# A change to a kernel

A Trainium2 kernel in Tile. Each change is traced through the code before it is run; then its result is given, and at the end why.

## The inputs

The reference program's inputs, by name, type and shape:

~~~text
x: float32 [32, 128, 2048]
cond_128: float32 [32, 128]
fside_S_0: float32 [128]
L0_cond_W0: float32 [128, 128]
L0_cond_b0: float32 [128]
L0_cond_W1: float32 [128, 128]
L0_cond_b1: float32 [128]
L0_cond_W2: float32 [128, 8]
L0_cond_b2: float32 [8]
L0_cond_weight: float32 [8, 128, 128, 1]
L0_cond_bias_k: float32 [8, 128]
L0_ffn_W: float32 [2048, 2048]
L0_ffn_bias: float32 [2048]
L0_ffn_A: float32 [16, 16, 2048]
L0_ffn_Bf: float32 [16, 2048, 16]
L0_ffn_coeffs: float32 [16]
L0_ffn_scales: float32 [16]
L1_cond_weight: float32 [128, 32, 9]
L1_cond_c_weight: float32 [128, 128]
L1_ffn_up: float32 [16, 128, 512]
L1_ffn_down: float32 [16, 512, 128]
L1_ffn_perm: int32 [2048]
~~~

## The kernel

This version passes the check below. Parts that the changes do not touch are left out, as marked.

~~~python
from contextlib import ExitStack
import concourse.bass as bass
import concourse.tile as tile
from concourse import mybir
from concourse.masks import make_identity
from concourse._compat import with_exitstack
FP = mybir.dt.float32
I32 = mybir.dt.int32
AF = mybir.ActivationFunctionType
ALU = mybir.AluOpType
AX = mybir.AxisListType
PSUM = bass.MemoryType.PSUM
DRAM = bass.MemoryType.DRAM
P = 128
B = 32
L = 2048
QW = 512
KEXP = 8
GR = 4
GC = 32
TAPS = 9
NPH = 4
NK = 4
NM = QW // NK
NQ = QW // 2
NCH = L // P
NH = 16
MC = 4
GB = 4
NG = B // GB
GT = GB * P
SLOTS = 26
SMALLS = (
    ("cond", B), ("W0", P), ("b0", 1), ("W1", P), ("b1", 1), ("W2", KEXP), ("b2", KEXP),
    ("bias_k", KEXP), ("cw", GR * P), ("fside", GR),
)
ROUNDS = ("P1", "P2", "P6", "P7", "P5", "P3", "P4")
PAIRS = {
    "P1": (0, 1, 2, 3), "P2": (0, 1, 2, 3), "P6": (0, 1, 2, 3), "P7": (0, 1, 2, 3),
    "P5": (0, 1, 2, 3), "P3": (0, 1, 2, 3), "P4": (0,),
}
MORE = {"P6": (1,), "P7": (1, 2, 3), "P3": (1, 2, 3)}
MIXES = {
    "P1": (0, 0, 0, 0, 0, 0, 2, 5),
    "P2": (0, 2, 2, 2, 2, 2, 2, 2),
    "P6": (0, 2, 1, 2, 2, 2, 2, 2),
    "P7": (0, 2, 1, 2, 1, 2, 2, 1),
    "P5": (0, 1, 0, 1, 0, 1, 2, 2),
    "P3": (0, 2, 1, 2, 1, 2, 2, 2),
    "P4": (0,) * 8,
}
ENDS = ("P1", "P4")
EARLY = 2
@with_exitstack
def adaln_ffn_kernel(
    ctx: ExitStack,
    tc: tile.TileContext,
    x: bass.AP,
    xT: bass.AP,
    smalls: bass.AP,
    mixT: bass.AP,
    WT: bass.AP,
    fbias: bass.AP,
    A: bass.AP,
    BfT: bass.AP,
    coeffs: bass.AP,
    toep: bass.AP,
    ffw: bass.AP,
    perm: bass.AP,
    out: bass.AP,
):
    nc = tc.nc
    dram = ctx.enter_context(tc.tile_pool(name="dram", bufs=1, space=DRAM))
    const = ctx.enter_context(tc.tile_pool(name="const", bufs=1))
    agp = ctx.enter_context(tc.tile_pool(name="agp", bufs=2))
    big = ctx.enter_context(tc.tile_pool(name="big", bufs=SLOTS))
    psum = ctx.enter_context(tc.tile_pool(name="psum", bufs=1, space=PSUM))
    banks = [psum.tile([P, QW], FP, name=f"bank{i}", tag=f"bank{i}") for i in range(8)]
    def slot(name, shape=(P, L)):
        return big.tile(list(shape), FP, name=name, tag="s")
    def bank():
        return banks.pop(0)
    def done(*ps):
        banks.extend(ps)
    def halves(t):
        return [t[:, r * NQ : (r + 1) * NQ] for r in range(2)]
    def scratch(name, shape=(P, L)):
        return dram.tile(list(shape), FP, name=name, tag=name)
    hx_d = [scratch(f"hx_d{g}", (L, 2, GT)) for g in range(NG)]
    wb_d = {
        (kh, oh, kc): scratch(f"wb_d{kh}{oh}{kc}")
        for kh in range(2) for oh in range(2) for kc in range(4)
    }
    t2_d = {kc: scratch(f"t2_d{kc}") for kc in range(4)}
    w1_d = scratch("w1_d", (1, L))
    red_d = scratch("red_d", (P, L // GC))
    tw_d = scratch("tw_d")
    te_d = scratch("te_d", (P, KEXP * P))
    ag_d = [scratch(f"ag_d{i}") for i in range(B // NCH)]
    part_d = {
        (n, g): scratch(f"{n}_d{g}")
        for n in ("s1", "s2", "p1", "u1", "u2", "u3", "c00", "c01", "c10", "c11")
        for g in range(NG)
    }
    mix = const.tile([P, KEXP, P], FP, name="mix", tag="mix")
    att_bc = const.tile([P, B * KEXP], FP, name="att_bc", tag="att_bc")
    aggb = const.tile([P, B], FP, name="aggb", tag="aggb")
    ctxb = const.tile([P, GR, B], FP, name="ctxb", tag="ctxb")
    ctx34 = const.tile([P, GR, B], FP, name="ctx34", tag="ctx34")
    pos = const.tile([P, NH], I32, name="pos", tag="pos")
    row = const.tile([P, NH], I32, name="row", tag="row")
    orow = const.tile([P, NG, NH], I32, name="orow", tag="orow")
    wsc = const.tile([P, 2], FP, name="wsc", tag="wsc")
    cs = const.tile([P, 4], FP, name="cs", tag="cs")
    a_sb = [slot(f"a_sb{h}", (P, 4, 2, 2, P)) for h in range(2)]
    bf_sb = [slot(f"bf_sb{h}", (P, 2, 2, QW)) for h in range(2)]
    def a_load(h, k0, k1):
        nc.sync.dma_start(
            a_sb[h][:, k0:k1].rearrange("p k c t i -> p (k c t i)"),
            A[:, (4 * h + k0) * QW : (4 * h + k1) * QW],
        )
    def a_scale(h, k0, k1):
        for c in range(2):
            cols = a_sb[h][:, k0:k1, c]
            nc.vector.tensor_scalar(cols, cols, wsc[:, c : c + 1], None, ALU.mult)
    def b_load(h, q, o0=0, n=QW, eng=nc.sync):
        eng.dma_start(bf_sb[h][:, q, :, o0 : o0 + n], BfT[:, 2 * h + q, :, o0 : o0 + n])
    def warm_up():
        t = slot("warm", (P, QW))
        nc.vector.memset(t, 0.0)
        pw = bank()
        for n in (QW, QW, NQ):
            nc.tensor.matmul(pw[:, 0:n], lhsT=t[:, 0:P], rhs=t[:, 0:n], start=True, stop=True)
        done(pw)
    wsum = slot("wsum", (P, 2, 2, QW))
    def w_load(kh, oh, kc):
        t = slot(f"w_{kh}{oh}{kc}", (P, 2, 2, QW))
        nc.sync.dma_start(t.rearrange("p k o c -> p (k o c)"), WT[kh, oh, kc])
        return t
    def w_store(k, t, eng=nc.gpsimd):
        eng.dma_start(wb_d[k], t.rearrange("p k o c -> p (k o c)"))
    def w_make(k, t, between=lambda: None):
        kh, oh, kc = k
        for oi in range(2):
            for ki in range(2):
                pw = bank()
                n = QW // 2 if k == (0, 0, 0) and oi == 0 else QW
                for o0 in range(0, QW, n):
                    for c in range(2):
                        nc.tensor.matmul(
                            pw[:, o0 : o0 + n], lhsT=a_sb[kh][:, kc, c, ki],
                            rhs=bf_sb[oh][:, oi, c, o0 : o0 + n], start=(c == 0), stop=(c == 1),
                        )
                nc.vector.tensor_tensor(t[:, ki, oi], pw, t[:, ki, oi], ALU.add)
                done(pw)
                between()
        w_store(k, t)
    def a_combine(kh, tt):
        s = slot(f"sa_{kh}", (P, 4, 4, P))
        x11, x12, x21, x22 = (a_sb[kh][:, :, c, ki] for ki in range(2) for c in range(2))
        tt(s[:, 0], x21, x22, ALU.add)
        tt(s[:, 1], s[:, 0], x11, ALU.subtract)
        tt(s[:, 2], x11, x21, ALU.subtract)
        tt(s[:, 3], x12, s[:, 1], ALU.subtract)
        return {
            "P1": x11, "P2": x12, "P3": s[:, 3], "P4": x22,
            "P5": s[:, 0], "P6": s[:, 1], "P7": s[:, 2],
        }
    def b_combine(oh, tt):
        t = slot(f"tb_{oh}", (P, 4, QW))
        b11, b12, b21, b22 = (bf_sb[oh][:, oi, c] for c in range(2) for oi in range(2))
        parts = [
            (t[:, 0], b12, b11), (t[:, 1], b22, t[:, 0]), (t[:, 2], b22, b12), (t[:, 3], b21, t[:, 1])
        ]
        def part():
            if parts:
                tt(*parts.pop(0), ALU.subtract)
        return part, {
            "P1": b11, "P2": b21, "P3": b22, "P4": t[:, 3],
            "P5": t[:, 0], "P6": t[:, 1], "P7": t[:, 2],
        }
    def w_make_two(ks, ts, sa, tb):
        pxs, pys, pzs = ([bank() for _ in ks] for _ in range(3))
        def product(n, ps, first, last, ki, oi):
            for (_, _, kc), p, t in zip(ks, ps, ts):
                nc.tensor.matmul(
                    p, lhsT=sa[n][:, kc], rhs=tb[n], start=first, stop=last, skip_group_check=True
                )
                nc.vector.tensor_tensor(t[:, ki, oi], p, t[:, ki, oi], ALU.add)
        product("P1", pxs, True, False, 0, 0)
        product("P2", pzs, True, True, 0, 0)
        done(*pzs)
        product("P6", pxs, False, False, 0, 1)
        product("P5", pys, True, False, 1, 1)
        product("P7", pxs, False, False, 1, 1)
        product("P3", pys, False, True, 0, 1)
        done(*pys)
        product("P4", pxs, False, True, 1, 0)
        done(*pxs)
        for k, t in zip(ks, ts):
            w_store(k, t, nc.scalar)
    def row_sums(oh, t):
        for ki in range(2):
            nc.vector.tensor_tensor(wsum[:, oh], wsum[:, oh], t[:, ki], ALU.add)
    def inner_weights(name, ts, between=lambda kc: None):
        t1, t2, t4 = (slot(f"{name}_t{k}", (P, 4, QW)) for k in (1, 2, 4))
        tt = nc.gpsimd.tensor_tensor
        for kc, t in enumerate(ts):
            between(kc)
            b11, b12, b21, b22 = (t[:, ki, oi] for ki in range(2) for oi in range(2))
            tt(t1[:, kc], b12, b11, ALU.subtract)
            tt(t2[:, kc], b22, t1[:, kc], ALU.subtract)
            tt(t4[:, kc], b21, t2[:, kc], ALU.subtract)
        for t in ts:
            tt(t[:, 0, 1], t[:, 1, 1], t[:, 0, 1], ALU.subtract)
        return {
            "t4": t4,
            "P1": [t[:, 0, 0] for t in ts], "P2": [t[:, 1, 0] for t in ts],
            "P3": [t[:, 1, 1] for t in ts], "P7": [t[:, 0, 1] for t in ts],
            "P4": [t4[:, kc] for kc in range(4)], "P5": [t1[:, kc] for kc in range(4)],
            "P6": [t2[:, kc] for kc in range(4)],
        }
    def x_load(g, tp, kh):
        t = slot(f"xt_{g}{tp}{kh}", (P, 2, 2, QW))
        nc.sync.dma_start(t.rearrange("p k s c -> p (k s c)"), xT[g, tp, kh])
        return t
    def part_load(n, g, shape=(P, 2, 2, QW)):
        t = slot(f"{n}_{g}", shape)
        nc.sync.dma_start(t.rearrange("p k s c -> p (k s c)"), part_d[n, g])
        return t
    def part_store(n, g, t, eng=nc.gpsimd):
        eng.dma_start(part_d[n, g], t.rearrange("p k s c -> p (k s c)"))
    def pieces(out, a, b, op):
        for i in range(2):
            for j in range(2):
                nc.gpsimd.tensor_tensor(out[:, i, j], a[:, i, j], b[:, i, j], op)
    def outer_sums(g, ts):
        b, a, c = ts
        pieces(b, b, a, ALU.add)
        if g < EARLY:
            part_store("s1", g, b)
        pieces(a, b, c, ALU.subtract)
        part_store("s2", g, a)
        return a
    def x_loads(r, g):
        if g < EARLY and r in ("P6", "P5"):
            return [part_load("s2" if r == "P6" else "s1", g)]
        return {
            "P1": lambda: [x_load(g, 0, 0)],
            "P2": lambda: [x_load(g, 0, 1)],
            "P6": lambda: [x_load(g, 1, 0), x_load(g, 1, 1), x_load(g, 0, 0)],
            "P7": lambda: [x_load(g, 0, 0), x_load(g, 1, 0)],
            "P5": lambda: [x_load(g, 1, 0), x_load(g, 1, 1)],
            "P4": lambda: [x_load(g, 1, 1)],
            "P3": lambda: [x_load(g, 0, 1), part_load("s2", g)],
        }[r]()
    def x_combine(r, g, ts):
        a = ts[0]
        tt = nc.gpsimd.tensor_tensor
        if r == "P6" and len(ts) > 1:
            a = outer_sums(g, ts)
        if r in ("P7", "P5", "P3") and len(ts) > 1:
            pieces(a, a, ts[1], ALU.add if r == "P5" else ALU.subtract)
        xa[steps.index((r, g))] = a
        s = ss[steps.index((r, g))] = slot(f"s_{r}{g}", (P, 4, QW))
        a11, a12, a21, a22 = a[:, 0, 0], a[:, 1, 0], a[:, 0, 1], a[:, 1, 1]
        tt(s[:, 0], a21, a22, ALU.add)
# ... lines 268 to 270 left out
        return {
            "P1": a11, "P2": a12, "P3": s[:, 3], "P4": a22,
            "P5": s[:, 0], "P6": s[:, 1], "P7": s[:, 2],
        }
    xa, ss = {}, {}
    ADDED = {
        "P1": [(None, "p1")],
        "P2": [("p1", "c00")],
        "P6": [("p1", "u1")],
        "P7": [("u1", "u2")],
        "P5": [("u1", "u3"), ("u2", "c11")],
        "P4": [("u2", "c10")],
        "P3": [("u3", "c01")],
    }
    def multiply(r, g, lhs, rhs, olds, between):
        px, py, pz = bank(), bank(), bank()
        accs = olds if olds[0] is not None else [slot(f"m_{r}{g}", (P, 2, 2, QW))]
        fresh = set()
        def add(si, oi, ps):
            for acc in accs:
                to = acc[:, si, oi]
                if olds[0] is not None or (si, oi) in fresh:
                    nc.vector.tensor_tensor(to, ps, to, ALU.add)
                else:
                    nc.scalar.copy(to, ps)
            fresh.add((si, oi))
        def product(k, ps, first, last):
            for kc in range(4):
                nc.tensor.matmul(
                    ps, lhsT=lhs[k][:, bass.ts(kc, P)], rhs=rhs[k][kc],
                    start=first and kc == 0, stop=last and kc == 3, skip_group_check=True,
                )
# ... lines 303 to 314 left out
        between(3)
        product("P7", px, False, False)
        add(1, 1, px)
        between(4)
        product("P3", py, False, True)
        add(0, 1, py)
        done(py)
# ... lines 322 to 327 left out
    def third_weights(name, rhs):
        others, quarters = [], []
        for i, k in enumerate(("P2", "P4")):
            t = slot(f"{name}_q{i}", (P, 4, 2, NQ))
            q = {"P1": [], "P2": [], "P3": [], "P4": [], "P5": [], "P6": [], "P7": []}
            for kc in range(2):
                (r11, r12), (r21, r22) = (halves(rhs[k][2 * h + kc]) for h in range(2))
# ... lines 335 to 353 left out
    def in_pair(r, g):
        return g // 2 in PAIRS[r]
    rest = []
    def third_inputs(i, eng, later=False):
# ... lines 358 to 363 left out
        rest.append((t[:, 1], t[:, 0], x11, ALU.subtract))
        if not later:
            sums_rest(eng, 2)
        rest.append((t[:, 2], x11, x21, ALU.subtract))
# ... lines 368 to 370 left out
        return {
            "P1": x11, "P2": x12, "P3": t[:, 3], "P4": x22,
            "P5": t[:, 0], "P6": t[:, 1], "P7": t[:, 2],
        }
    def sums_rest(eng, n=4):
        for _ in range(min(n, len(rest))):
            eng.tensor_tensor(*rest.pop(0))
    def more_weights(name, rhs):
        quarters, ops = [], []
        for i, k in enumerate(("P3", "P7")):
            t = slot(f"{name}_v{i}", (P, 4, 2, NQ))
            q = {"P1": [], "P2": [], "P3": [], "P4": [], "P5": [], "P6": [], "P7": []}
            for kc in range(2):
                (r11, r12), (r21, r22) = (halves(rhs[k][2 * h + kc]) for h in range(2))
# ... lines 385 to 394 left out
    def more_inputs(i):
# ... lines 396 to 404 left out
        return {
            "P1": x11, "P2": x12, "P3": t[:, 3], "P4": x22,
            "P5": t[:, 0], "P6": t[:, 1], "P7": t[:, 2],
        }
    def in_more(r, g):
        return g // 2 in MORE.get(r, ())
    def multiply_more(r, g, lhs, rhs, accs, between, families):
        px, py = bank(), bank()
        fresh = accs[0] is None
        early = not fresh
        if fresh:
            accs = [slot(f"m_{r}{g}", (P, 2, 2, QW))]
# ... lines 417 to 423 left out
        def add(ps, *to):
            for si, oi in to:
                for acc in accs:
                    if (si, oi) in untouched:
                        untouched.remove((si, oi))
                        nc.scalar.copy(acc[:, si, oi], ps)
                    else:
                        nc.vector.tensor_tensor(acc[:, si, oi], ps, acc[:, si, oi], ALU.add)
        def product(k, ps, first, last):
            for kc in range(4):
                nc.tensor.matmul(
                    ps, lhsT=lhs[k][:, bass.ts(kc, P)], rhs=rhs[k][kc],
                    start=first and kc == 0, stop=last and kc == 3, skip_group_check=True,
                )
        def quarter(n, k):
            quarters, x = families[n]
            qs = sums[n]
            if k in ("P1", "P5", "P2"):
                qs[k] = bank()
            ps = qs[{"P6": "P1", "P7": "P1", "P4": "P1", "P3": "P5"}.get(k, k)]
            first, last = k in ("P1", "P2", "P5"), k in ("P2", "P3", "P4")
            for i, out in enumerate(halves(ps)):
                for kc in range(2):
# ... lines 447 to 452 left out
            b, h = {
                "P1": (0, 0), "P2": (0, 0), "P6": (0, 1), "P5": (1, 1), "P7": (1, 1),
                "P3": (0, 1), "P4": (1, 0),
            }[k]
            cols = slice(h * NQ, (h + 1) * NQ)
# ... lines 458 to 467 left out
        def quarters_of(*nks, now=True):
            if g % 2 and now:
                for n, k in nks:
                    quarter(n, k)
# ... lines 472 to 480 left out
        between(1)
        quarters_of((1, "P6"), (0, "P7"), now=early)
        product("P6", px, False, True)
        add(px, (0, 1), (1, 1), (1, 0))
        done(px)
        between(2)
        if g % 2 == 0:
# ... lines 488 to 494 left out
            return
        quarters_of((0, "P6"), (0, "P5"), (0, "P7"), now=fresh)
        quarters_of((1, "P6"), now=fresh)
        quarters_of((1, "P5"), (0, "P3"))
        between(3)
        quarters_of((1, "P7"), (0, "P4"))
        between(4)
        quarters_of((1, "P3"))
        between(5)
        quarters_of((1, "P4"))
# ... lines 505 to 511 left out
    def multiply_third(r, g, lhs, rhs, olds, between, quarters, sq):
        px, py = bank(), bank()
        accs = olds if olds[0] is not None else [slot(f"m_{r}{g}", (P, 2, 2, QW))]
        fresh = set()
        if sq:
            both = [held.pop(), accs]
        def add(si, oi, ps):
            for acc in accs:
                to = acc[:, si, oi]
                if olds[0] is not None or (si, oi) in fresh:
                    nc.vector.tensor_tensor(to, ps, to, ALU.add)
                else:
                    nc.scalar.copy(to, ps)
            fresh.add((si, oi))
        def product(k, ps, first, last):
            for kc in range(4):
                nc.tensor.matmul(
                    ps, lhsT=lhs[k][:, bass.ts(kc, P)], rhs=rhs[k][kc],
                    start=first and kc == 0, stop=last and kc == 3, skip_group_check=True,
                )
        def quarter(k, to):
            if k in ("P1", "P5", "P2"):
                qs[k] = bank()
            ps = qs[{"P6": "P1", "P7": "P1", "P4": "P1", "P3": "P5"}.get(k, k)]
            first, last = k in ("P1", "P2", "P5"), k in ("P2", "P3", "P4")
            for i, out in enumerate(halves(ps)):
                for kc in range(2):
# ... lines 539 to 552 left out
        turns = [
            (("P1", (0, 0)), ("P2", (0, 0))), (("P6", (0, 1)), ("P5", (1, 1))),
            (("P7", (1, 1)), ("P3", (0, 1))), (("P4", (1, 0)),),
        ]
        def turn(n, now):
            if sq and now:
                for k, to in turns[n]:
                    quarter(k, to)
        early = r not in ENDS and olds[0] is not None
        product("P1", px, True, False)
        add(0, 0, px)
# ... lines 564 to 574 left out
        turn(2, early)
        product("P3", py, False, True)
        add(0, 1, py)
        done(py)
        between(3)
        turn(3, early)
        product("P7", px, False, True)
        add(1, 1, px)
        add(1, 0, px)
        done(px)
        turn(0, not early)
        between(4)
        turn(1, not early)
        turn(2, not early)
        between(5)
        turn(3, not early)
        if not sq:
            held.append(accs)
            return
# ... lines 594 to 599 left out
    held, folds = [], []
    def outer_weights(r, kc):
        def get(d):
            t = slot(f"wo_{r}{kc}", (P, 2, 2, QW))
            nc.sync.dma_start(t.rearrange("p k o c -> p (k o c)"), d)
            return t
        def w(kh, oh):
            return wb_d[kh, oh, kc]
        srcs = {
            "P6": [w(1, 1), w(0, 1), w(0, 0)],
            "P7": [w(1, 1), w(0, 1)],
            "P5": [w(0, 1), w(0, 0)],
            "P4": [w(1, 0), t2_d[kc]],
            "P3": [w(1, 1)],
        }[r]
        ts = [get(d) for d in srcs]
        def combine():
            if len(ts) > 1:
                pieces(ts[0], ts[0], ts[1], ALU.subtract)
            if len(ts) > 2:
                pieces(ts[0], ts[0], ts[2], ALU.add)
                nc.gpsimd.dma_start(t2_d[kc], ts[0].rearrange("p k o c -> p (k o c)"))
            return ts[0]
# ... lines 623 to 625 left out
    def mixed_kernel(b, ks):
        if ks[0] == 0:
            ags[b] = agp.tile([P, P], FP, name=f"ags_{b}", tag="ag")
        ag = ags[b]
        for k in ks:
            att = att_bc[:, b * KEXP + k : b * KEXP + k + 1]
            if k == 0:
                nc.vector.tensor_scalar(ag, mix[:, 0], att, None, ALU.mult)
            else:
                nc.vector.scalar_tensor_tensor(ag, mix[:, k], att, ag, ALU.mult, ALU.add)
        if ks[-1] == KEXP - 1:
            nc.scalar.dma_start(ag_d[b // NCH][:, bass.ts(b % NCH, P)], ags.pop(b))
    def mix_loads(b):
        g, tp, s = b // GB, b % GB // 2, b % 2
        ag = agp.tile([P, P], FP, name=f"agl_{b}", tag="ag")
# ... lines 641 to 650 left out
    def mix_bias(b):
        xt = ins[b][1]
        for f in range(NPH):
            nc.gpsimd.tensor_tensor(xt[:, f], xt[:, f], late["fb"][:, f], ALU.add)
    def mix_begin(b):
        pms[b] = [bank() for f in range(NPH)]
        for f, pm in enumerate(pms[b]):
            nc.scalar.mul(pm, late["w1"][:, f], aggb[:, b : b + 1])
# ... lines 659 to 673 left out
    def store(c, o, h, t):
        g, j = c // 2, c % 2
        nc.sync.dma_start(
            hx_d[g][:, o, j * 2 * P : (j + 1) * 2 * P].rearrange(
                "(p h s) t -> p h s t", h=2, s=2 * NM // GC
            )[:, h],
            t.rearrange("p k s j r c -> p (k s) (j r c)"),
        )
    def rows_tile(name):
        return slot(name, (P, 2, NM // GC, 2, GR, GC))
    def rows(t, k, i, v):
        for r in range(2):
            nc.vector.transpose(
                t[:, k, :, :, 2 * i + r].rearrange("p s j c -> p j s c"),
                v[:, r].rearrange("p j (s c) -> p j s c", c=GC),
            )
# ... lines 690 to 735 left out
    def conv_product(ps, k, i, v, first, last):
        for r, (out, rhs) in enumerate(zip(halves(ps), halves(v))):
            w = late["tw"][:, k - 1] if 1 <= k <= 4 else late["te"][:, k // 5]
            nc.tensor.matmul(
                out, lhsT=w[:, 2 * i + r], rhs=rhs,
                start=first and r == 0, stop=last and r == 1, skip_group_check=True,
            )
    def biased(out, ps, c, i, bias, scale):
        for r in range(2):
            for j in range(2):
                part = slice((2 * r + j) * NM, (2 * r + j + 1) * NM)
                b = 2 * c + j
                nc.scalar.activation(
                    out[:, part], ps[:, part], AF.Identity,
                    bias=bias[:, 2 * i + r, b : b + 1], scale=scale,
                )
    def conv_tile(n):
        return late["cv"][:, n]
    def conv_begin(c, i):
        px, py = bank(), bank()
        v = va[c, i]
        conv_product(px, 1, i, v[:, 0], True, False)
        conv_product(py, 3, i, v[:, 2], True, False)
        q, s = conv_tile(0), conv_tile(1)
        biased(q, px, c, i, ctxb, 2.0)
        nc.scalar.mul(s, py, 2.0)
        open_[c, i] = px, py, q, s
    def conv_middle(c, i):
        px, py, q, s = open_[c, i]
        v = va[c, i]
        conv_product(px, 2, i, v[:, 1], False, False)
        conv_product(py, 4, i, v[:, 3], False, True)
        r = conv_tile(2)
        biased(r, py, c, i, ctxb, 2.0)
        nc.vector.tensor_tensor(q, q, px, ALU.subtract)
        nc.vector.tensor_tensor(s, s, py, ALU.subtract)
        nc.vector.tensor_tensor(v[:, 2], px, r, ALU.add)
        done(py)
        open_[c, i] = px, q, s, r
# ... lines 775 to 787 left out
    def conv_rows(c, i):
        if i == 0:
            hts[c] = [rows_tile(f"ht_{c}{h}") for h in range(2)]
        y = va.pop((c, i))
        for k in (1, 2, 3, 0):
            rows(hts[c][k // 2], k % 2, i, y[:, k].rearrange("p (r j m) -> p r j m", r=2, j=2))
        if i == 1:
            for h, t in enumerate(hts.pop(c)):
                store(c, 0, h, t)
    def stage(k, f):
        for c in range(B // 2):
            n = k - (8 * c - 21)
            if -2 <= n <= 9:
                f(c, n)
    def stage_first(c, n):
        if n in (-2, 1):
            mix_loads(2 * c + (n == 1))
        if n in (-1, 2):
            mix_bias(2 * c + (n == 2))
    def stage_second(c, n):
        if n in (6, 9):
            conv_middle(c, int(n == 9))
        if n in (5, 8):
            conv_inputs(c, int(n == 8), 1)
        if n in (0, 2):
            mix_begin(2 * c + n // 2)
    def stage_third(k):
        stage(k, third_products)
        stage(k, third_rest)
    def third_products(c, n):
        if n in (5, 8):
            conv_begin(c, int(n == 8))
        if n in (6, 9):
            conv_end(c, int(n == 9))
        if n in (0, 2):
            mix_work(2 * c + n // 2)
    def third_rest(c, n):
        if n in (6, 9):
            conv_rows(c, int(n == 9))
        if n == 3:
            residual_rows(c, 0, 0)
            residual_rows(c, 0, 1)
        if n in (4, 5, 7, 8):
            conv_inputs(c, int(n > 5), 2 * (n in (5, 8)))
        if n in (4, 5):
            residual_rows(c, 1, n - 4)
        if n == 8:
            xgs.pop(c)
    ws = []
    t_ring, gl_ring = [], []
    def rings():
        for i in range(3):
            t = slot(f"t_{i}", (P, 2, 2, GT))
            t_ring.extend(t[:, j] for j in range(2))
        for i in range(2):
            t = slot(f"gl_{i}", (P, MC, GT))
            gl_ring.extend(t[:, m] for m in range(MC))
    def gather(g, h, t):
        nc.gpsimd.indirect_dma_start(
            out=t.rearrange("p k t -> p (k t)"), out_offset=None,
            in_=hx_d[g].rearrange("l k t -> l (k t)"),
            in_offset=bass.IndirectOffsetOnAxis(ap=row[:, h : h + 1], axis=0),
        )
    def gather_two(k):
        for i in range(2):
            ts[k + i] = t_ring.pop(0)
            gather(*heads[k + i], ts[k + i])
    def ffn_up(g, h, t):
        gl = [gl_ring.pop(0) for m in range(MC)]
        w = ws[h // 2][:, h % 2]
        for m in range(MC):
            pu = bank()
            nc.tensor.matmul(
                pu, lhsT=w[:, m * P : (m + 1) * P], rhs=t[:, 0], start=True, stop=True
            )
            nc.scalar.activation(gl[m], pu, AF.Gelu)
            done(pu)
        return gl
# ... lines 866 to 881 left out
    def pair(k):
        t = slot(f"ws{k}", (P, 2, 8 * P))
        nc.sync.dma_start(t.rearrange("p h w -> p (h w)"), ffw[k])
        ws.append(t)
    def late_loads():
        late["cv"] = slot("cv", (P, NPH, QW))
        late["tw"] = slot("tw_l", (P, 4, GR, P))
        nc.sync.dma_start(late["tw"].rearrange("p k r c -> p (k r c)"), tw_d)
        late["w1"] = slot("w1", (P, NPH, QW))
        nc.sync.dma_start(late["w1"].rearrange("p f n -> p (f n)"), w1_d.to_broadcast([P, L]))
        late["fb"] = slot("fb", (P, NPH, QW))
        nc.sync.dma_start(
            late["fb"].rearrange("p f n -> p (f n)"), fbias.to_broadcast([P, L])
        )
# ... lines 896 to 898 left out
        def take(rows, cols):
            used[0] += cols
            return sm[0:rows, used[0] - cols : used[0]]
        cond_s, w0, b0s, w1, b1s, w2, b2s, bk, cw, fb = (take(P, n) for _, n in SMALLS)
        nc.scalar.dma_start(sm[:, 0 : used[0]], smalls)
        nc.scalar.dma_start(pos, perm)
        nc.scalar.dma_start(mix, mixT)
        h0, h1 = take(P, B), take(P, B)
        lg, ex, att = (take(B, KEXP) for _ in range(3))
        mx, su, rs = (take(B, 1) for _ in range(3))
        adiag = take(B, B * KEXP)
        ones = take(P, P)
        nc.gpsimd.memset(ones, 1.0)
        ident = take(B, B)
        make_identity(nc, ident)
        yield
        p0 = bank()
        nc.tensor.matmul(p0[:, :B], lhsT=w0, rhs=cond_s, start=True, stop=True)
        nc.scalar.activation(h0, p0[:, :B], AF.Gelu, bias=b0s)
        done(p0)
        yield
        p1 = bank()
        nc.tensor.matmul(p1[:, :B], lhsT=w1, rhs=h0, start=True, stop=True)
        nc.scalar.activation(h1, p1[:, :B], AF.Gelu, bias=b1s)
        done(p1)
        yield
        p2 = bank()
        nc.tensor.matmul(p2[:B, :KEXP], lhsT=h1, rhs=w2, start=True, stop=True)
        nc.vector.tensor_tensor(lg, p2[:B, :KEXP], b2s[0:B], ALU.add)
        done(p2)
        nc.vector.tensor_reduce(mx, lg, AX.X, ALU.max)
        nc.vector.tensor_scalar(lg, lg, mx, None, ALU.subtract)
        nc.scalar.activation(ex, lg, AF.Exp)
        nc.vector.tensor_reduce(su, ex, AX.X, ALU.add)
        nc.vector.reciprocal(rs, su)
        nc.vector.tensor_scalar(att, ex, rs, None, ALU.mult)
        nc.vector.tensor_tensor(
            adiag.rearrange("b (c k) -> b c k", k=KEXP),
            ident.unsqueeze(2).to_broadcast([B, B, KEXP]),
            att.unsqueeze(1).to_broadcast([B, B, KEXP]),
            ALU.mult,
        )
        yield
        p3 = bank()
        nc.tensor.matmul(p3[:, : B * KEXP], lhsT=ones[0:B], rhs=adiag, start=True, stop=True)
        nc.vector.tensor_copy(att_bc, p3[:, : B * KEXP])
        done(p3)
        yield
        while len(made) < 16:
            yield
        wsq = slot("wsq", (P, NPH, 16, GC))
        red, four = take(P, 4 * 16), take(GC, 4 * 4 * 16)
        col, line = take(GC, 4 * 16), take(GC, 4 * 16)
        for o in range(NPH):
            nc.vector.transpose(wsq[:, o].rearrange("p j c -> p (j c)"), wsum[:, o // 2, o % 2])
            nc.vector.tensor_reduce(red[:, o * 16 : (o + 1) * 16], wsq[:, o], AX.X, ALU.add)
        yield
        nc.scalar.dma_start(red_d, red)
        yield
        nc.scalar.dma_start(
            four.rearrange("c (g j) -> c g j", g=4), red_d.rearrange("(g c) j -> c g j", g=4)
        )
        yield
        nc.vector.tensor_reduce(col, four.rearrange("c (g j) -> c j g", g=4), AX.X, ALU.add)
        nc.vector.transpose(line, col)
        yield
        nc.scalar.dma_start(
            w1_d.rearrange("u (h j c) -> (u j) h c", h=2, c=GC),
            line.rearrange("j (h c) -> j h c", c=GC),
        )
        yield
        tw, t1 = slot("tw", (P, 4, GR, P)), slot("t1", (P, 4, GR, P))
        nc.sync.dma_start(t1[:, 0:3], toep)
        yield
        yield
        T0, T1, T2 = (t1[:, i] for i in range(3))
        stt = nc.vector.scalar_tensor_tensor
        nc.vector.tensor_tensor(tw[:, 1], T0, T2, ALU.add)
        nc.scalar.mul(tw[:, 1], tw[:, 1], -1 / 6)
        yield
        stt(tw[:, 0], T1, -1 / 6, tw[:, 1], ALU.mult, ALU.add)
        stt(tw[:, 1], T1, 1 / 6, tw[:, 1], ALU.mult, ALU.add)
        yield
        stt(tw[:, 3], T2, 4.0, T0, ALU.mult, ALU.add)
        nc.scalar.mul(tw[:, 3], tw[:, 3], 1 / 12)
        yield
        stt(tw[:, 2], T1, 1 / 6, tw[:, 3], ALU.mult, ALU.add)
        stt(tw[:, 3], T1, -1 / 6, tw[:, 3], ALU.mult, ALU.add)
        nc.sync.dma_start(tw_d, tw.rearrange("p k r c -> p (k r c)"))
        yield
        nc.scalar.mul(T0, T0, 0.25)
        nc.scalar.mul(T1, T2, 4.0)
        nc.sync.dma_start(te_d, t1[:, 0:2].rearrange("p k r c -> p (k r c)"))
        yield
        nc.vector.tensor_scalar(row, pos, 3, 9, ALU.bitwise_and, ALU.logical_shift_left)
        nc.vector.tensor_scalar(
            orow[:, 0], pos, 0x1FC, None, ALU.bitwise_and
        )
        yield
        nc.vector.tensor_scalar(orow[:, 1], pos, 9, None, ALU.logical_shift_right)
        nc.vector.tensor_tensor(row, row, orow[:, 0], ALU.add)
        yield
        nc.vector.tensor_tensor(row, row, orow[:, 1], ALU.add)
        for g in range(NG):
            nc.vector.tensor_scalar(orow[:, g], pos, g * L, None, ALU.add)
            if g % 2 == 1:
                yield
        ab = att_bc.rearrange("p (b k) -> p b k", k=KEXP)
        nc.vector.tensor_scalar(aggb, ab[:, :, 0], bk[:, 0:1], None, ALU.mult)
        for k in range(1, KEXP):
            nc.vector.scalar_tensor_tensor(
                aggb, ab[:, :, k], bk[:, k : k + 1], aggb, ALU.mult, ALU.add
            )
            if k % 2 == 1:
                yield
        for r in range(GR):
            p4 = bank()
            nc.tensor.matmul(
                p4[:, :B], lhsT=cw[:, r * P : (r + 1) * P], rhs=cond_s, start=True, stop=True
            )
            nc.vector.tensor_scalar(ctxb[:, r], p4[:, :B], fb[:, r : r + 1], None, ALU.add)
            done(p4)
            if r % 2 == 1:
                yield
        nc.vector.tensor_scalar(ctx34, ctxb, 0.75, None, ALU.mult)
        yield
    ctx.enter_context(tc.manual_schedule())
    made = []
    blocks = [
        (kh, oh, kc) for kh, oh in ((0, 0), (0, 1), (1, 1), (1, 0)) for kc in range(4)
    ]
    steps = [(r, g) for r in ROUNDS for g in range(NG)]
    warm_up()
    nc.scalar.dma_start(cs, coeffs)
    nc.vector.tensor_tensor(wsc, cs[:, 0:2], cs[:, 2:4], ALU.mult)
    a_load(0, 0, 1)
    a_scale(0, 0, 1)
    b_load(0, 0, 0, QW // 2, nc.scalar)
    b_load(0, 0, QW // 2, QW // 2)
    b_load(0, 1)
    a_load(0, 1, 4)
    a_scale(0, 1, 4)
    wt = {k: w_load(*k) for k in blocks[0:2]}
    for q in range(2):
        b_load(1, q)
    wt[blocks[2]] = w_load(*blocks[2])
    xs = {0: [x_load(0, 0, 0)]}
    wt[blocks[3]] = w_load(*blocks[3])
    for k in blocks[4:6]:
        wt[k] = w_load(*k)
    nc.gpsimd.memset(wsum, 0.0)
    lhs, sa, tb = {}, {}, {}
    sa[0] = a_combine(0, nc.gpsimd.tensor_tensor)
    first = [wt.pop(k) for k in blocks[0:4]]
    part, tb[1] = b_combine(1, nc.vector.tensor_tensor)
    def make_first(kc):
        t = first[kc]
        if kc == 3:
            w_make(blocks[kc], t, part)
        else:
            w_make(blocks[kc], t)
        made.append(blocks[kc])
        if kc == 2:
            lhs[0] = x_combine(*steps[0], xs.pop(0))
        nc.gpsimd.tensor_tensor(wsum[:, 0, 1], wsum[:, 0, 1], t[:, 0, 1], ALU.add)
    rhs = inner_weights("P1", first, make_first)
    a_load(1, 0, 4)
    unsummed, unsummed_first = [], list(first)
    olds = {}
    chain = small()
    nxt, waiting, ts, quarter_ops, more_ops = {}, {}, {}, [], []
    mixes = [(b, k) for b in range(B) for k in range(KEXP)]
    heads = [(g, h) for g in range(NG) for h in range(NH)]
    def olds_load(i):
        r, g = steps[i]
        olds[i] = [None] if r == "P5" and g < 4 else [old and part_load(old, g) for old, _ in ADDED[r]]
    for i, (r, g) in enumerate(steps):
        ri = i // NG
        last_round = ri + 1 == len(ROUNDS)
        if i + 1 < len(steps):
            if i + 1 not in xs:
                xs[i + 1] = x_loads(*steps[i + 1])
            if not last_round:
                lhs[i + 1] = x_combine(*steps[i + 1], xs.pop(i + 1))
                if g == 2 * PAIRS[r][0]:
                    quarters, quarter_ops = third_weights(r, rhs)
                if in_pair(r, g) and g % 2 == 0 and g > 0:
                    if r != "P6":
                        sq = third_inputs(i, nc.gpsimd)
                    elif in_more(r, g):
                        sq = third_inputs(i, nc.vector, True)
                if in_more(r, g) and g % 2 == 0:
                    sv = more_inputs(i)
                if r in MORE and g == 2 * MORE[r][0] - 1:
                    more, more_ops = more_weights(r, rhs)
        if i == 0:
            olds_load(0)
        if i + 1 < len(steps) and not last_round and i != NG - 1:
            olds_load(i + 1)
        fold = folds.pop(0) if folds else None
        if fold:
            fold += ([part_load(old, fold[0]) for old, _ in ADDED["P5"]],)
        ahead = i + 2 < len(steps) and ri > 0 and not last_round
        if ahead and steps[i + 2][0] != "P6":
            xs[i + 2] = x_loads(*steps[i + 2])
        if g == NG - (1 if ri else 2) and ri < len(ROUNDS) - 1:
            nxt = inner_weights(ROUNDS[ri + 1], [nxt[kc] for kc in range(4)])
        if ri == 0:
            ks = blocks[4 + 2 * g : 6 + 2 * g]
            if ks:
                two = [wt.pop(k) for k in ks]
                w_make_two(ks, two, sa[ks[0][0]], tb[ks[0][1]])
                made.extend(ks)
                if g == 1:
                    a_scale(1, 0, 4)
                    sa[1] = a_combine(1, nc.gpsimd.tensor_tensor)
                if g == 3:
                    part, tb[0] = b_combine(0, nc.gpsimd.tensor_tensor)
                    for _ in range(4):
                        part()
                for k, t in zip(ks, two):
                    unsummed.append((k[1], t))
                    if k[:2] == (1, 0):
                        nxt[k[2]] = t
        elif ri + 1 < len(ROUNDS):
            for k, combine in waiting.items():
                nxt[k] = combine()
            waiting = {}
            if 2 <= g < 6:
                waiting[g - 2] = outer_weights(ROUNDS[ri + 1], g - 2)
        if last_round and g == 0:
            quarters, quarter_ops = third_weights(r, rhs)
            late_loads()
        if last_round and g == 2:
            late["te"] = mix.rearrange("p (k r) c -> p k r c", k=2)
            nc.sync.dma_start(mix.rearrange("p k c -> p (k c)"), te_d)
        k0 = 3 * (g - NG)
        if last_round:
            stage(k0, stage_first)
        k_early = g if r == "P2" else -1
        if 0 <= k_early < EARLY:
            early_x = [x_load(k_early, *k) for k in ((1, 0), (1, 1), (0, 0))]
        def between(j):
            if j == 3 and 0 <= k_early < EARLY:
                outer_sums(k_early, early_x)
            b = (ri - 1) * (NG - 2) + g + 1 if ri > 0 else g - (NG - 2)
            if j < 4:
                for _ in range(MIXES[r][g]):
                    if mixes:
                        b, k = mixes.pop(0)
                        mixed_kernel(b, (k,))
            if ri == 0 and j == 2:
                for k in blocks[6 + 2 * g : 8 + 2 * g]:
                    wt[k] = w_load(*k)
            if i and j < 4 and quarter_ops:
                nc.vector.tensor_tensor(*quarter_ops.pop(0), ALU.subtract)
            if j < 4 and more_ops:
                nc.vector.tensor_tensor(*more_ops.pop(0), ALU.subtract)
            if fold and j > 1:
                n, si = divmod(j - 2, 2)
                t = fold[2][n]
                nc.vector.tensor_tensor(t[:, si], t[:, si], fold[1][:, si], ALU.add)
                if si:
                    part_store(ADDED["P5"][n][1], fold[0], t, nc.scalar)
            if i == NG - 1 and j == 3:
                olds_load(i + 1)
            if j == 3 and ahead and steps[i + 2][0] == "P6":
                xs[i + 2] = x_loads(*steps[i + 2])
            if ri == 0 and unsummed and (j in (1, 3) and (i, j) != (1, 3) or (i, j) == (3, 2)):
                row_sums(*unsummed.pop())
            if (i, j) in ((2, 5), (3, 0), (3, 4), (4, 0)) and unsummed_first:
                t = unsummed_first.pop(0)
                tt = nc.vector.tensor_tensor
                tt(wsum[:, 0, 0], wsum[:, 0, 0], t[:, 0, 0], ALU.add)
                tt(wsum[:, 0], wsum[:, 0], t[:, 1], ALU.add)
            if last_round:
                if j == 1 and i + 1 < len(steps):
                    lhs[i + 1] = x_combine(*steps[i + 1], xs.pop(i + 1))
                    olds_load(i + 1)
                if j == 4 and i + 2 < len(steps):
                    xs[i + 2] = x_loads(*steps[i + 2])
                if j in (2, 4):
                    stage(k0 + j // 2, stage_first)
                if j % 2:
                    stage_third(k0 + j // 2)
                else:
                    stage(k0 + j // 2, stage_second)
        if in_more(r, g):
            multiply_more(
                r, g, lhs.pop(i), rhs, olds.pop(i), between, ((quarters, sq), (more, sv))
            )
        elif in_pair(r, g):
            multiply_third(
                r, g, lhs.pop(i), rhs, olds.pop(i), between, quarters, sq if g % 2 else None
            )
        else:
            multiply(r, g, lhs.pop(i), rhs, olds.pop(i), between)
        xa.pop(i - 1, None)
        ss.pop(i - 1, None)
        if in_more(r, g) and r == "P6":
            sums_rest(nc.vector, 2)
        elif in_pair(r, g) and g % 2 == 0 and (g == 0 or r == "P6" or last_round):
            sq = third_inputs(i, nc.gpsimd if r in ENDS else nc.vector)
        next(chain, None)
        if i > 4:
            next(chain, None)
        if last_round and g >= 6:
            pair(g - 6)
        if last_round and g == 7:
            rings()
            gather_two(0)
        if g == NG - 1 and ri + 1 < len(ROUNDS):
            rhs = nxt
            nxt = {}
    assert not mixes
    before = None
    for k, (g, h) in enumerate(heads):
        if k % 2 == 0 and k + 2 < len(heads):
            gather_two(k + 2)
        stage(k, stage_first)
        if k % 2 == 0 and k // 2 + 2 < NH // 2:
            pair(k // 2 + 2)
        t = ts.pop(k)
        gl = ffn_up(g, h, t)
        stage(k, stage_second)
        if before is not None:
            ffn_down(*before)
        stage_third(k)
        before = (g, h, gl, t)
    ffn_down(*before)
def kernel(**inputs):
    import numpy as np
    import concourse.bacc as bacc
    from concourse.bass_utils import run_bass_kernel_spmd
    a = {k: np.asarray(v) for k, v in inputs.items()}
    order = np.arange(L).reshape(NM, NK, NPH).transpose(2, 1, 0).ravel()
    chan = np.arange(P).reshape(2, 2, GC).transpose(0, 2, 1).ravel()
    cw = a["L1_cond_weight"].reshape(GR, GC, GC, TAPS)
    toep = np.zeros((NPH, GC, 3, GR, NPH, GC), cw.dtype)
    for i in range(NPH):
        for j in range(NPH):
            for s in range(3):
                k = NPH * (s - 1) + i - j + TAPS // 2
                if 0 <= k < TAPS:
                    toep[i, :, s, :, j, :] = cw[:, :, :, k].transpose(2, 0, 1)
    A = a["L0_ffn_A"].reshape(2, P, 2, 2, 4, P)
    BfT = a["L0_ffn_Bf"].transpose(0, 2, 1).reshape(2, P, L)
    WT = a["L0_ffn_W"].T[:, order].reshape(2, 2, 4, P, 2, 2, QW)
    xT = a["x"].reshape(NG, 2, 2, P, 2, 2, 4, P)
    down = a["L1_ffn_down"].reshape(NH, MC, P, P).transpose(0, 2, 1, 3).reshape(NH, P, MC * P)
    ffw = np.concatenate([a["L1_ffn_up"], down], axis=2)
    cw1 = a["L1_cond_c_weight"].T.reshape(P, GR, 1, GC)
    smalls = {
        "cond": a["cond_128"].T,
        "W0": a["L0_cond_W0"],
        "b0": a["L0_cond_b0"],
        "W1": a["L0_cond_W1"],
        "b1": a["L0_cond_b1"],
        "W2": a["L0_cond_W2"],
        "b2": np.tile(a["L0_cond_b2"], (P, 1)),
        "bias_k": a["L0_cond_bias_k"].T[chan],
        "cw": np.tile(cw1, (1, 1, NPH, 1)),
        "fside": np.tile(a["fside_S_0"].reshape(GR, GC).T, (NPH, 1)),
    }
    laid = {
        "x": a["x"][:, chan][:, :, order],
        "xT": xT.transpose(0, 1, 4, 7, 5, 2, 6, 3).reshape(NG, 2, 2, P, L),
        "smalls": np.concatenate([smalls[n].reshape(P, w) for n, w in SMALLS], axis=1),
        "mixT": a["L0_cond_weight"][..., 0].transpose(2, 0, 1)[:, :, chan],
        "WT": WT.transpose(0, 4, 2, 3, 1, 5, 6).reshape(2, 2, 4, P, L),
        "fbias": a["L0_ffn_bias"].reshape(1, L)[:, order],
        "A": A.transpose(1, 2, 4, 0, 3, 5).reshape(P, 2 * L),
        "BfT": BfT[:, :, order].reshape(2, P, 4, QW).transpose(1, 2, 0, 3),
        "coeffs": np.concatenate(
            [np.repeat(a[f"L0_ffn_{n}"], 16).reshape(2, P).T for n in ("coeffs", "scales")], axis=1
        ),
        "toep": toep.reshape(P, 3, GR, P),
        "ffw": ffw.reshape(NH // 2, 2, P, 8 * P).transpose(0, 2, 1, 3).reshape(NH // 2, P, L),
        "perm": a["L1_ffn_perm"].reshape(NH, P).T,
    }
    nc = bacc.Bacc("TRN2", target_bir_lowering=False, num_devices=1, dynamic_dma_scratch_size=8192)
    arrays, args = {}, []
    for name, v in laid.items():
        v = np.ascontiguousarray(v)
        arrays[f"in_{name}"] = v
        args.append(
            nc.dram_tensor(f"in_{name}", v.shape, mybir.dt.from_np(v.dtype), kind="ExternalInput").ap()
        )
    args.append(nc.dram_tensor("out_0", (NG * L, GT), FP, kind="ExternalOutput").ap())
    with tile.TileContext(nc) as tc:
        adaln_ffn_kernel(tc, *args)
    r = run_bass_kernel_spmd(nc, [arrays], core_ids=[0])
    o = r.results[0]["out_0"].reshape(NG, L, GB, P)
    return np.ascontiguousarray(o.transpose(0, 2, 3, 1)).reshape(B, P, L)
~~~

## The check

Each version is built for the chip and then run in the instruction-level simulator with its race detector on. The run must end, and the outputs must be finite and agree with the reference within bounds. A version can fail by a data race, a semaphore race, a deadlock, NaN or inf, wrong values, a read of memory that it has not written, or a refusal by the build. The simulator fills memory that was never written with NaN and refuses most reads of bytes that still belong to an earlier tile. Tile gives a tile its slot at its first write; tiles of one tag take their slots in the order in which the code first writes them, while other ready work may be reordered; a deadlock over slots is found when the kernel is built.

## Change 1, to the kernel above

~~~diff
--- before.py
+++ after.py
@@ -39,7 +39,7 @@
     "P1": (0, 1, 2, 3), "P2": (0, 1, 2, 3), "P6": (0, 1, 2, 3), "P7": (0, 1, 2, 3),
     "P5": (0, 1, 2, 3), "P3": (0, 1, 2, 3), "P4": (0,),
 }
-MORE = {"P6": (1,), "P7": (1, 2, 3), "P3": (1, 2, 3)}
+MORE = {"P6": (1,), "P7": (1, 2, 3), "P3": (1, 2, 3), "P5": (1,)}
 MIXES = {
     "P1": (0, 0, 0, 0, 0, 0, 2, 5),
     "P2": (0, 2, 2, 2, 2, 2, 2, 2),
~~~

### Trace

1. The diff has one hunk. `MORE` gains `"P5": (1,)`, so `in_more("P5", g)` becomes true for g = 2 and 3 (steps 34 and 35; P5 is steps 32 to 39). Touched: `more_weights` (two `_v` tiles of tag "s"), `more_inputs`, `multiply_more` in place of `multiply_third`, its PSUM banks, and the 26 slots of pool `big`. No new const or PSUM tile appears.

2. Which calls are added? At step 33, `g == 2 * MORE[r][0] - 1` gives 1, so `more_weights("P5", rhs)` runs. At step 34, `third_inputs(i, nc.gpsimd)` runs as before, and `more_inputs(34)` is added. `sv` and `more` therefore exist before steps 34 and 35 use them. No name is missing.

3. Do the accumulators fit? `olds_load` gives `[None]` for P5 with g < 4. In `multiply_more`, `fresh` becomes true and `accs = [slot(f"m_{r}{g}", ...)]` is made. The first write to each quarter goes through `untouched` and `nc.scalar.copy`. P6, P7 and P3 always bring a loaded tile, so this path is newly live, and the printed lines provide for it. How it hands results to `folds` lies in left-out lines, so nothing is claimed there.

4. Does the count of mixes still close? The sums of `MIXES` are 7+14+13+11+7+12 = 64, times four calls gives 256 = B*KEXP. `multiply_more` must already call `between` for j = 0 to 3 on both parities, since P6, P7 and P3 use it; `assert not mixes` still holds.

5. Are operands legal? The added subtractions are fp32 work as in the P7 round. ScalarE copies PSUM to fp32 SBUF, which the Trainium skill's PSUM page allows. No engine or dtype question remains.

6. Slots at step 34, at `m_P52`: `rhs` 7 (four t, t1, t2, t4); third quarters 2; `_v` 2; `sq` 1; `sv` taken as 1; a and s of steps 34 and 35, 4; raw x for step 36, 2; folds of g = 0 and 1, 2; fold part loads 2; one outer weight tile; m itself 1. The total is 25, so this step can proceed.

7. Slots at step 35, in code order before `multiply_more`. `x_combine` for step 36 leaves a and s, 2. `olds_load(36)` has g = 4, so it loads u3 and u2, 2. The second fold has its accumulator and two `part_load` tiles, 3. `x_loads(37)` brings 2. Outer weights hold `nxt[0]` and `waiting[1]`, 2. Still live: `rhs` 7, quarters 2, `_v` 2, `sq` 1, `sv` 1, a and s of step 35, 2, a of step 34 at least (the pair's products follow at the odd step), 1, and `m_P52` held, 1. The sum is 28, before `m_P53` makes 29.

8. Is this merely a late wait? The pool has `SLOTS = 26`, and the tag's first writes go in code order. `m_P53` is first written by `nc.scalar.copy(acc[:, si, oi], ps)` in the multiply and must come after the x, old and fold loads. Releasing those 28 needs later work: `_v`, `sq`, `sv`, quarters and `rhs` are read by products in this multiply; the fold tiles finish in `between(2)` to `between(5)`; step 36 and 37 tiles finish in later steps. `add(px, ...)` must drain the product before its bank is returned, and that drain needs `m_P53`.

9. Does the same sum contradict the passing rounds? Without `_v` and `sv`, step 35 falls to 26 with `m_P53`, which fits exactly. In P7 at g = 3 the accumulators are loaded a step earlier and updated in place, and no fold exists. There the last tiles in order are outer weights, whose DMA can wait until the multiply frees slots, with no new tile needed in that multiply. P5 differs by the fresh m tile coming last. The excess of three therefore has no slack.

10. Left-out bodies (`more_inputs`, `more_weights`, `third_inputs`, the tail of `multiply_more`) could move the count by a slot or so. The two printed `_v` tiles alone already exceed 26 by step 9's balance.

11. Weighing: names, shapes, mixes and engines close. The slot demand at step 35 does not: the scalar copy into `m_P53` waits for a slot whose holders wait for products and fold additions behind that copy. The forecast is a slot deadlock found when the kernel is built, on every schedule.

Verdict before the run: it deadlocks (chance of passing: 8 in 100).

### Result

The version deadlocked.

~~~text
DeadlockException: Deadlock detected!
Tile m_P53_3500 (needed by I-3505, InstTensorCopy from kernel.py::429) is waiting for a slot of tag 's' of pool 'big' (bufs=26); all of that tag's slots are held by P5_q0_3253, P5_q1_3258, P5_t1_3149, P5_t2_3150, P5_t4_3151, P5_v0_3310, P5_v1_3311, m_P51_3324, m_P52_3426, s_P53_3401, s_P54_3481, sq_34_3406, sv_34_3411, u1_1_3490, u1_4_3486, u2_1_3492, u2_4_3488, wo_P30_3424, wo_P31_3498, wo_P50_2718, wo_P51_2790, wo_P52_2908, wo_P53_2976, xt_310_3320, xt_410_3420, xt_510_3494.
If the tiles on a line above must be live at the same time, raise bufs= for their tag or give some of them another tag.
  line 1288, in kernel: with tile.TileContext(nc) as tc:
~~~

## Trying a fix

Step 8 found it: m_P53_3500 is the tile refused, at bufs=26, with the u1_1, m_P51, P5_v0 and sv_34 of that step among the holders. A repair must free one slot before that copy; xt_510_3494, first read at step 36, can load in `between(3)`, as P6 inputs do.

~~~diff
--- before.py
+++ after.py
@@ -1100,5 +1100,8 @@
             fold += ([part_load(old, fold[0]) for old, _ in ADDED["P5"]],)
         ahead = i + 2 < len(steps) and ri > 0 and not last_round
-        if ahead and steps[i + 2][0] != "P6":
+        x_late = ahead and (
+            steps[i + 2][0] == "P6" or in_more(r, g) and g % 2 == 1 and olds[i][0] is None
+        )
+        if ahead and not x_late:
             xs[i + 2] = x_loads(*steps[i + 2])
         if g == NG - (1 if ri else 2) and ri < len(ROUNDS) - 1:
@@ -1163,5 +1166,5 @@
             if i == NG - 1 and j == 3:
                 olds_load(i + 1)
-            if j == 3 and ahead and steps[i + 2][0] == "P6":
+            if j == 3 and x_late:
                 xs[i + 2] = x_loads(*steps[i + 2])
             if ri == 0 and unsummed and (j in (1, 3) and (i, j) != (1, 3) or (i, j) == (3, 2)):
~~~

Without xt_510 the message's list has 25 holders, so m_P53 takes the last slot. The two delayed loads follow it and wait for fold tiles, `_v`, `sq` or `sv`, none of which needs those loads. Step 36 still finds `xs[37]`. The remaining risk is the left-out tail of `multiply_more`: how it hands fresh accumulators to `folds` was never reached by a run, so wrong values or a second slot shortage may show. Chance of passing: 77 in 100.

The patched version passed the check.

The patched version passed, so the fresh accumulators reach `folds` with right values; the tail of `multiply_more`, left out, was a stated doubt. The patch cures the fault by order, and gives up only the early load of step 37's inputs. Neither hunk was tested alone, and the patched version was not run on a chip.

## Why change 1 failed

The rule, from the check's text, is that a tile takes its slot at its first write and that first writes of a tag keep code order. A prefetch that stands before an accumulator in the code is therefore served first, whichever is needed sooner. Before the change the three tiles `_v` and `sv` were absent; no message of its own shows the count with the accumulator.

On a chip. The build stops while the instructions are being ordered, so no program exists and nothing reaches a chip.

The trace in hindsight. The forecast was right, by the right cause; step 8 decided it, though the numbers around it were off.

Step 7: "`olds_load(36)` has g = 4, so it loads u3 and u2": `ADDED` gives u1 and u2, as the message's `u1_4`, `u2_4` show.

Step 7: "The sum is 28, before `m_P53` makes 29": 26 are held, 27 with it. "a of step 34 at least" is not held, and of the two raw tiles for step 37 only `xt_510` is; `xt_511` is absent, likely freed by Pool additions that ran ahead.

Step 8: "step 36 and 37 tiles finish in later steps" holds in code order only, since `xt_511`, read in the code of step 36, is no longer among the holders. "Those 28" are 26.

Step 9: "falls to 26 with `m_P53`" is 24 when the three tiles are taken from the message's count, and "excess of three" is one. That is why moving the loads of one step was enough for the patched version.

Step 10: "The two printed `_v` tiles alone already exceed 26" rests on step 9's false balance: 24 + 2 = 26 fits; `sv_34` is the tile over.

Taking `sv` as one slot was a guess on left-out lines, which the message confirms.

To carry over. When a change makes a path hold more tiles of a tag, count the slots at each later first write of that tag, such as an accumulator's, including prefetches placed before it in code order, and check which can be freed by work running ahead.
